# A change to a kernel

A Trainium2 kernel in Tile for eight cores. Each change is traced through the code before it is run; then its result is given, and at the end why.

## The inputs

From the reference program:

~~~python
kernel_name = 'mk_xattn_seq_d2_seqx_r4_8bc5f0'
~~~

The reference program's inputs, by name, type and shape, before any split over the cores:

~~~text
x: bfloat16 [16, 112, 256]
ctx_768: bfloat16 [16, 375, 192]
L0_xattn_ln1_g: bfloat16 [4, 256]
L0_xattn_ln1_b: bfloat16 [4, 256]
L0_xattn_w_qkv: bfloat16 [4, 256, 3072]
L0_xattn_w_sa_o: bfloat16 [4, 1024, 256]
L0_xattn_b_sa_o: bfloat16 [4, 256]
L0_xattn_ln2_g: bfloat16 [4, 256]
L0_xattn_ln2_b: bfloat16 [4, 256]
L0_xattn_w_q: bfloat16 [4, 256, 1024]
L0_xattn_w_kv: bfloat16 [4, 192, 2048]
L0_xattn_w_ca_o: bfloat16 [4, 1024, 256]
L0_xattn_b_ca_o: bfloat16 [4, 256]
L0_xattn_ln3_g: bfloat16 [4, 256]
L0_xattn_ln3_b: bfloat16 [4, 256]
L0_xattn_w_ff1: bfloat16 [4, 256, 1024]
L0_xattn_b_ff1: bfloat16 [4, 1024]
L0_xattn_w_ff2: bfloat16 [4, 1024, 256]
L0_xattn_b_ff2: bfloat16 [4, 256]
L1_xattn_W_proj: bfloat16 [192, 256]
L1_xattn_b_proj: bfloat16 [256]
L1_xattn_g_state: bfloat16 [256]
L1_xattn_beta_state: bfloat16 [256]
L1_xattn_g_input: bfloat16 [256]
L1_xattn_beta_input: bfloat16 [256]
L1_xattn_g_out: bfloat16 [256]
L1_xattn_beta_out: bfloat16 [256]
L1_xattn_W_u: bfloat16 [512, 256]
L1_xattn_b_u: bfloat16 [256]
L1_xattn_W_r: bfloat16 [512, 256]
L1_xattn_b_r: bfloat16 [256]
L1_xattn_W_n: bfloat16 [512, 256]
L1_xattn_b_n: bfloat16 [256]
~~~

## The kernel

This version passes the check below.

~~~python
import concourse.bass as bass
from concourse import mybir
from concourse.masks import make_identity
F = mybir.dt.float32
B = mybir.dt.bfloat16
AF = mybir.ActivationFunctionType
ALU = mybir.AluOpType
DEPTH, NB, N, S, D, CT, H, DH, MLP = 4, 2, 112, 375, 256, 192, 16, 64, 1024
INNER = H * DH
CH = 125
PADQ = 16
EPS = 1e-5
RLO, RHI = 1e-25, 1e25
def input_shard_spec():
    m = ("core_a", "core_b", "hbm")
    return {"x": (m, None, None), "ctx_768": (m, None, None)}
class Rot:
    def __init__(self, tiles):
        self.t, self.i = tiles, -1
    def next(self):
        self.i += 1
        return self.t[self.i % len(self.t)]
def kernel(tc, ins, outs):
    nc = tc.nc
    out = outs[0]
    L0 = lambda k: ins["L0_xattn_" + k]
    L1 = lambda k: ins["L1_xattn_" + k]
    kp = tc.sbuf_pool(name="keep", bufs=1)
    with kp as kp:
        K = {}
        with tc.sbuf_pool(name="const", bufs=1) as cp, tc.sbuf_pool(name="wp", bufs=1) as wp, \
                tc.sbuf_pool(name="wk", bufs=2) as wk, tc.psum_pool(name="ps", bufs=1) as pp:
            fast(tc, ins, L0, L1, K, kp, cp, wp, wk, pp)
        bad = nc.values_load(K["flag"][0:1, 0:1])
        with tc.If(bad != 0, preferred_fallthrough_block=False):
            with tc.sbuf_pool(name="sw", bufs=1) as wp, tc.sbuf_pool(name="sk", bufs=2) as wk, \
                    tc.psum_pool(name="sps", bufs=2) as pp:
                slow(tc, ins, L0, L1, K, wp, wk, pp)
        res, every = K["res"], K["every"]
        with tc.collective(replica_groups=[list(range(8))], shared_outs=[every[:]], sems=1) as cc:
            (recv,) = cc.sems
            cc.remote_dma_broadcast_einops(every[:], res[:].rearrange("p b d -> p (b d)"), remote_sem=recv, repeat="R p f -> S p R f")
            cc.wait_inc(recv, 16, acquire=[every[:]])
        nc.sync.dma_start(out=out.rearrange("(r b) n d -> n r b d", b=NB), in_=every[:].rearrange("p r (b d) -> p r b d", b=NB))
def fast(tc, ins, L0, L1, K, kp, cp, wp, wk, pp):
        nc = tc.nc
        def s_t():
            return pp.tile([128, 512], F, name="sc", tag="sc", bufs=3)
        def mm_t():
            return pp.tile([128, 512], F, name="ch", tag="ch", bufs=3)
        def f_t():
            return pp.tile([128, 512], F, name="fl", tag="fl", bufs=2)
        def o_t(shape, dt=F):
            return pp.tile(shape, dt, name="ch", tag="ch", bufs=3)
        ident = K["ident"] = kp.tile([128, 128], B, name="ident")
        make_identity(nc, ident[:])
        xr0 = K["xr0"] = kp.tile([N, NB, D], B, name="xr0")
        nc.sync.dma_start(out=xr0[:], in_=ins["x"].rearrange("b n d -> n b d"))
        cx = cp.tile([CH, NB, 3, CT], B, name="cx")
        for b in range(NB):
            nc.sync.dma_start(out=cx[:, b], in_=ins["ctx_768"][b].rearrange("(c p) d -> p c d", p=CH))
        rows = ["ln1_g", "ln1_b", "ln2_g", "ln2_b", "ln3_g", "ln3_b"]
        prow = cp.tile([128, 128], B, name="prow")
        nc.gpsimd.memset(prow[:], 0.0)
        pidx, r = K.setdefault("pidx", {}), 0
        for k in rows:
            nc.scalar.dma_start(out=prow[r:r + 8, :], in_=L0(k).rearrange("l (k p) -> (l k) p", p=128))
            pidx[k] = r
            r += 8
        nc.scalar.dma_start(out=prow[r:r + 32, :], in_=L0("b_ff1").rearrange("l (k p) -> (l k) p", p=128))
        pidx["b_ff1"] = r
        r += 32
        for k in ("b_proj", "g_state", "beta_state", "g_input", "beta_input", "b_r"):
            nc.scalar.dma_start(out=prow[r:r + 2, :], in_=L1(k).rearrange("(k p) -> k p", p=128))
            pidx[k] = r
            r += 2
        par = K["par"] = kp.tile([128, 128], F, name="par")
        def pcol(k, i):
            return par[:, pidx[k] + i:pidx[k] + i + 1]
        KK = {"sa_o": 8, "q": 2, "ca_o": 8, "ff1": 2, "ff2": 8}
        W = {}
        def load_qkv(l):
            W["qkv", l] = w = wp.tile([128, 2, 3 * INNER], B, name="w_qkv", bufs=2)
            src = L0("w_qkv")[l].rearrange("(k p) n -> p k n", p=128)
            for j in range(3):
                nc.sync.dma_start(out=w[:, :, j * INNER:(j + 1) * INNER], in_=src[:, :, j * INNER:(j + 1) * INNER])
        def load_kv(l):
            W["kv", l] = wkv[l % 2]
            src = L0("w_kv")[l]
            nc.sync.dma_start(out=wkv[l % 2][:, 0, :], in_=src[0:128, :])
            nc.sync.dma_start(out=wkv[l % 2][0:64, 1, :], in_=src[128:192, :])
        def load_w(nm, l):
            w = L0("w_" + nm)[l]
            W[nm, l] = wp.tile([128, KK[nm], w.shape[1]], B, name="w_" + nm)
            nc.sync.dma_start(out=W[nm, l][:], in_=w.rearrange("(k p) n -> p k n", p=128))
        used = {}
        def after(nm, l):
            used[nm, l] = used.get((nm, l), 0) + 1
            if used[nm, l] == NB and l + 1 < DEPTH:
                load_w(nm, l + 1)
        wkv = [cp.tile([128, 2, 2 * INNER], B, name=f"wkv{i}") for i in range(2)]
        for t in wkv:
            nc.vector.memset(t[64:128, 1, :], 0.0)
        load_qkv(0)
        load_kv(0)
        for nm in KK:
            load_w(nm, 0)
        load_qkv(1)
        load_kv(1)
        bias3 = K["bias3"] = {}
        for k in ("b_sa_o", "b_ca_o", "b_ff2"):
            bias3[k] = kp.tile([N, DEPTH * D], B, name="bc_" + k)
            nc.scalar.dma_start(out=bias3[k][:], in_=L0(k).rearrange("l d -> (l d)").partition_broadcast(N))
        bias1 = K["bias1"] = {}
        for k in ("g_out", "beta_out", "b_u", "b_n", "b_proj"):
            bias1[k] = kp.tile([128, D], B, name="bc1_" + k)
            nc.scalar.dma_start(out=bias1[k][:], in_=L1(k)[:].partition_broadcast(128))
        mhalf = K["mhalf"] = kp.tile([128, 1], F, name="mhalf")
        nc.gpsimd.memset(mhalf[:], -0.5)
        tp = o_t([128, 128], B)
        nc.tensor.transpose(tp[:], prow[:], ident[:])
        nc.vector.tensor_copy(par[:], tp[:])
        xs = []
        for b in range(NB):
            x = wk.tile([N, D], F, name=f"x{b}", tag=f"x{b}", bufs=2)
            nc.vector.tensor_copy(x[:], xr0[:, b])
            xs.append(x)
        ctxT = K["ctxT"] = kp.tile([128, 2, 768], B, name="ctxT")
        nc.gpsimd.memset(ctxT[:], 0.0)
        for b in range(NB):
            for c in range(3):
                t0 = b * S + c * CH
                tp = o_t([128, 256], B)
                nc.tensor.transpose(tp[:, 0:CH], cx[:, b, c, 0:128], ident[0:CH, 0:CH])
                nc.tensor.transpose(tp[0:64, 128:128 + CH], cx[:, b, c, 128:192], ident[0:CH, 0:CH])
                nc.vector.tensor_copy(ctxT[:, 0, t0:t0 + CH], tp[:, 0:CH])
                nc.scalar.copy(ctxT[0:64, 1, t0:t0 + CH], tp[0:64, 128:128 + CH])
        def rot(n, shape, name, dt=B, pad=None, ones=None):
            ts = []
            for i in range(n):
                t = cp.tile(shape, dt, name=f"{name}{i}")
                if pad is not None:
                    nc.gpsimd.memset(t[(slice(None),) + pad], 0.0)
                if ones is not None:
                    nc.gpsimd.memset(t[(slice(None),) + ones], 1.0)
                ts.append(t)
            return Rot(ts)
        hTs = [rot(3, [128, 2 * N + PADQ], f"hT{b}", pad=(slice(2 * N, None),)) for b in range(NB)]
        aTs = [rot(2, [128, 8 * N + PADQ], f"aT{b}", pad=(slice(8 * N, None),)) for b in range(NB)]
        qbs = [rot(2, [128, 16 * N], f"qb{b}", pad=(slice(None),)) for b in range(NB)]
        ks_ = [rot(1, [128, 8 * N + PADQ], f"ks{b}", pad=(slice(8 * N, None),)) for b in range(NB)]
        vss = [rot(1, [N, H, DH + 1], f"vs{b}", ones=(slice(None), slice(DH, None))) for b in range(NB)]
        e1s = [rot(3, [N, 4 * N + PADQ], f"e1{b}", pad=(slice(4 * N, None),)) for b in range(NB)]
        e2s = [rot(3, [CH, 12 * N + PADQ], f"e2{b}", pad=(slice(12 * N, None),)) for b in range(NB)]
        kTs = [cp.tile([128, 8, 384], B, name=f"kT{b}") for b in range(NB)]
        vcs = [cp.tile([CH, 3, H, DH + 1], B, name=f"vc{b}") for b in range(NB)]
        for b in range(NB):
            nc.gpsimd.memset(kTs[b][:, :, S:384], 0.0)
            nc.gpsimd.memset(vcs[b][:, :, :, DH:DH + 1], 1.0)
        def ln_stats(x):
            st = wk.tile([N, 6], F, name="st", bufs=4)
            mv = wk.tile([N, 2], F, name="mv", bufs=4)
            rs = wk.tile([N, 1], F, name="rs", bufs=4)
            nc.vector.bn_stats(st[:], x)
            nc.vector.bn_aggr(mv[:], st[:])
            nc.vector.tensor_scalar_add(mv[:, 1:2], mv[:, 1:2], EPS)
            nc.gpsimd.tensor_tensor(rs[:], mv[:, 1:2], mhalf[0:N], op=ALU.pow)
            return mv, rs
        def ln_T(b, x, g, bt, l):
            mv, rs = ln_stats(x[:])
            xn = wk.tile([N, D], B, name="xn", bufs=4)
            nc.vector.tensor_scalar(xn[:], x[:], mv[:, 0:1], rs[:], op0=ALU.subtract, op1=ALU.mult)
            return t_affine(b, xn, g, bt, l)
        def t_affine(b, xn, g, bt, l):
            hT = hTs[b].next()
            tp = o_t([128, 2, N], B)
            for k in range(2):
                nc.tensor.transpose(tp[:, k], xn[:, k * 128:(k + 1) * 128], ident[0:N, 0:N])
            for k in range(2):
                nc.vector.tensor_scalar(hT[:, k * N:(k + 1) * N], tp[:, k], pcol(g, 2 * l + k), pcol(bt, 2 * l + k),
                                        op0=ALU.mult, op1=ALU.add)
            return hT
        def ev(eng, o, i):
            if eng == "v":
                nc.vector.tensor_copy(o, i)
            else:
                nc.scalar.copy(o, i)
        def proj_T(w, hT, dst, engs, c0=0, bd=False):
            for g in range(2):
                ps = mm_t()
                for j in range(4):
                    m = g * 4 + j
                    for k in range(2):
                        nc.tensor.matmul(ps[:, j * N:(j + 1) * N], w[:, k, c0 + m * 128:c0 + (m + 1) * 128],
                                         hT[:, k * N:(k + 1) * N], start=k == 0, stop=k == 1)
                if bd:
                    d4 = dst[:, g * 8 * N:(g + 1) * 8 * N].rearrange("p (a i n) -> p a i n", i=2, n=N)
                    p3 = ps[:, 0:4 * N].rearrange("p (a n) -> p a n", n=N)
                    ev("v", d4[0:64, :, 0], p3[0:64])
                    ev("a", d4[64:128, :, 1], p3[64:128])
                else:
                    ev(engs[g % len(engs)], dst[:, g * 4 * N:(g + 1) * 4 * N], ps[:, 0:4 * N])
                yield 0.46
        def norm_group(O, attn, j, b, i):
            rc = rall[:, b, i * H + j * 4:i * H + j * 4 + 4]
            nc.vector.reciprocal(rc, O[0:N, :, DH])
            nc.vector.tensor_tensor(attn[:, j * 256:(j + 1) * 256].rearrange("p (h d) -> p h d", d=DH),
                                    O[0:N, :, 0:DH], rc.unsqueeze(2).to_broadcast([N, 4, DH]), op=ALU.mult)
        def attn_T(attn, aT, g, eng):
            tp = o_t([128, 4, N], B)
            for j in range(4):
                c = (g * 4 + j) * 128
                nc.tensor.transpose(tp[:, j], attn[:, c:c + 128], ident[0:N, 0:N])
            ev(eng, aT[:, g * 4 * N:(g + 1) * 4 * N].rearrange("p (a n) -> p a n", n=N), tp[:])
        def self_attn(b, q, kk, vs, aT, i):
            attn = wk.tile([N, INNER], B, name=f"attn{b}", bufs=2)
            for j in range(4):
                ps = s_t()
                e = e1s[b].next()
                for pl in range(2):
                    p = j * 2 + pl
                    nc.tensor.matmul(ps[:, pl * 2 * N:(pl + 1) * 2 * N], kk[:, p * N:p * N + 128],
                                     q[:, p * 2 * N:(p + 1) * 2 * N], start=True, stop=True)
                nc.scalar.activation(e[:, 0:4 * N], ps[0:N, 0:4 * N], AF.Exp, scale=0.125)
                O = o_t([128, 4, DH + 1])
                for hh in range(4):
                    nc.tensor.matmul(O[:, hh], e[:, hh * N:hh * N + 128], vs[:, j * 4 + hh], start=True, stop=True)
                norm_group(O, attn, j, b, i)
                yield 0.37
                if j % 2:
                    attn_T(attn, aT, j // 2, "a")
                    yield 0.23
        def cross_attn(b, q, kT, vc, aT, i):
            attn = wk.tile([N, INNER], B, name=f"attn{b}", bufs=2)
            for j in range(4):
                e = e2s[b].next()
                for u in range(3):
                    ps = s_t()
                    for v in range(2):
                        pl, c = (u * 2 + v) // 3, (u * 2 + v) % 3
                        p = j * 2 + pl
                        nc.tensor.matmul(ps[:, v * 2 * N:(v + 1) * 2 * N], kT[:, p, c * CH:c * CH + 128],
                                         q[:, p * 2 * N:(p + 1) * 2 * N], start=True, stop=True)
                    nc.scalar.activation(e[:, u * 4 * N:(u + 1) * 4 * N], ps[0:CH, 0:4 * N], AF.Exp, scale=0.125)
                    yield 0.23
                O = o_t([128, 4, DH + 1])
                for hh in range(4):
                    for c in range(3):
                        cc = (((hh // 2) * 3 + c) * 2 + hh % 2) * N
                        nc.tensor.matmul(O[:, hh], e[:, cc:cc + 128], vc[:, c, j * 4 + hh], start=c == 0, stop=c == 2)
                norm_group(O, attn, j, b, i)
                yield 0.4
                if j % 2:
                    attn_T(attn, aT, j // 2, "v")
                    yield 0.23
        def out_proj(aT, w, xb, b):
            ps = mm_t()
            for k in range(8):
                nc.tensor.matmul(ps[:, 0:D], aT[:, k * N:k * N + 128], w[:, k], start=k == 0, stop=k == 7)
            x = wk.tile([N, D], F, name=f"x{b}", tag=f"x{b}", bufs=2)
            nc.vector.tensor_tensor(x[:], ps[0:N, 0:D], xb[:], op=ALU.add)
            return x
        def add_bias(x, k, l):
            xb = wk.tile([N, D], F, name="xb", bufs=3)
            nc.gpsimd.tensor_tensor(xb[:], x[:], bias3[k][:, l * D:(l + 1) * D], op=ALU.add)
            return xb
        def kv_proj(l, b, w):
            kT, vc = kTs[b], vcs[b]
            for m in range(8):
                ps = f_t()
                for k in range(2):
                    nc.tensor.matmul(ps[:, 0:S], w[:, k, m * 128:(m + 1) * 128], ctxT[:, k, b * S:(b + 1) * S],
                                     start=k == 0, stop=k == 1)
                ev("a", kT[:, m, 0:S], ps[:, 0:S])
            for c in range(3):
                for hf in range(2):
                    ps = f_t()
                    for k in range(2):
                        t0 = b * S + c * CH
                        nc.tensor.matmul(ps[:], ctxT[:, k, t0:t0 + 128], w[:, k, INNER + hf * 512:INNER + (hf + 1) * 512],
                                         start=k == 0, stop=k == 1)
                    ev("v", vc[:, c, hf * 8:(hf + 1) * 8, 0:DH], ps[0:CH].rearrange("p (h d) -> p h d", d=DH))
        W1 = {}
        def load_w1():
            for k in ("W_proj", "W_u", "W_r", "W_n"):
                kk = 2 if k == "W_proj" else 4
                W1[k] = cp.tile([128, kk, D], B, name="w1_" + k)
                if k == "W_proj":
                    nc.gpsimd.memset(W1[k][:], 0.0)
                    nc.sync.dma_start(out=W1[k][:, 0], in_=L1(k)[0:128])
                    nc.sync.dma_start(out=W1[k][0:64, 1], in_=L1(k)[128:192])
                else:
                    nc.sync.dma_start(out=W1[k][:], in_=L1(k).rearrange("(k p) n -> p k n", p=128))
        def chain(b):
            x = xs[b]
            for l in range(DEPTH):
                if b == 0:
                    if 0 < l < DEPTH - 1:
                        load_qkv(l + 1)
                    if l == DEPTH - 1:
                        load_w1()
                w = W["qkv", l]
                hT = ln_T(b, x, "ln1_g", "ln1_b", l)
                xb = add_bias(x, "b_sa_o", l)
                yield 0.11
                q, kb, vs = qbs[b].next(), ks_[b].next(), vss[b].next()
                yield from proj_T(w, hT, q, "", bd=True)
                yield from proj_T(w, hT, kb, "av", c0=INNER)
                for hf in range(2):
                    ps = mm_t()
                    for k in range(2):
                        nc.tensor.matmul(ps[:], hT[:, k * N:k * N + 128], w[:, k, 2 * INNER + hf * 512:2 * INNER + (hf + 1) * 512],
                                         start=k == 0, stop=k == 1)
                    ev("v", vs[:, hf * 8:(hf + 1) * 8, 0:DH], ps[0:N].rearrange("p (h d) -> p h d", d=DH))
                    yield 0.53
                aT = aTs[b].next()
                yield from self_attn(b, q, kb, vs, aT, 2 * l)
                x = out_proj(aT, W["sa_o", l], xb, b)
                after("sa_o", l)
                yield 1.05
                kv_proj(l, b, W["kv", l])
                if b == NB - 1 and l + 2 < DEPTH:
                    load_kv(l + 2)
                hT = ln_T(b, x, "ln2_g", "ln2_b", l)
                xb = add_bias(x, "b_ca_o", l)
                yield 0.11
                q = qbs[b].next()
                yield from proj_T(W["q", l], hT, q, "", bd=True)
                after("q", l)
                aT = aTs[b].next()
                yield from cross_attn(b, q, kTs[b], vcs[b], aT, 2 * l + 1)
                x = out_proj(aT, W["ca_o", l], xb, b)
                after("ca_o", l)
                yield 1.05
                hT = ln_T(b, x, "ln3_g", "ln3_b", l)
                xb = add_bias(x, "b_ff2", l)
                yield 0.11
                gT = aTs[b].next()
                for g in range(2):
                    ps = mm_t()
                    for j in range(4):
                        m = g * 4 + j
                        for k in range(2):
                            nc.tensor.matmul(ps[:, j * N:(j + 1) * N], W["ff1", l][:, k, m * 128:(m + 1) * 128],
                                             hT[:, k * N:(k + 1) * N], start=k == 0, stop=k == 1)
                    for j in range(4):
                        m = g * 4 + j
                        nc.scalar.activation(gT[:, m * N:(m + 1) * N], ps[:, j * N:(j + 1) * N], AF.Gelu,
                                             bias=pcol("b_ff1", l * 8 + m))
                after("ff1", l)
                yield 0.94
                x = out_proj(gT, W["ff2", l], xb, b)
                after("ff2", l)
                yield 1.05
            yield from final(b, x)
        res = K["res"] = kp.tile([N, NB, D], B, name="res")
        K["every"] = kp.tile([N, 8, NB * D], B, name="every")
        NR = DEPTH * 2 * H + 1
        rall = cp.tile([N, NB, NR], F, name="rall")
        ones = cp.tile([N, 1], B, name="ones")
        nc.vector.memset(ones[:], 1.0)
        tok = [cp.tile([CH, 3, D + 1], B, name=f"tok{b}") for b in range(NB)]
        tokT = [cp.tile([128, 2, 384], B, name=f"tokT{b}") for b in range(NB)]
        def final(b, x):
            nc.gpsimd.memset(tokT[b][:, :, S:384], 0.0)
            nc.gpsimd.memset(tok[b][:, :, D:D + 1], 1.0)
            for m in range(2):
                ps = f_t()
                for k in range(2):
                    nc.tensor.matmul(ps[:, 0:S], W1["W_proj"][:, k, m * 128:(m + 1) * 128], ctxT[:, k, b * S:(b + 1) * S],
                                     start=k == 0, stop=k == 1)
                nc.vector.tensor_scalar_add(tokT[b][:, m, 0:S], ps[:, 0:S], pcol("b_proj", m))
            for c in range(3):
                ps = f_t()
                t0 = b * S + c * CH
                for k in range(2):
                    nc.tensor.matmul(ps[:, 0:D], ctxT[:, k, t0:t0 + 128], W1["W_proj"][:, k, :], start=k == 0, stop=k == 1)
                nc.vector.tensor_tensor(tok[b][:, c, 0:D], ps[0:CH, 0:D], bias1["b_proj"][0:CH], op=ALU.add)
            xh = wk.tile([N, D], B, name="xh")
            nc.vector.tensor_copy(xh[:], x[:])
            tp = o_t([128, 2, N], B)
            for k in range(2):
                nc.tensor.transpose(tp[:, k], xh[:, k * 128:(k + 1) * 128], ident[0:N, 0:N])
            xT = wk.tile([128, 2, N], B, name="xT")
            nc.vector.tensor_copy(xT[:], tp[:])
            psT = ln_T(b, x, "g_state", "beta_state", 0)
            ps = mm_t()
            for c in range(3):
                for k in range(2):
                    nc.tensor.matmul(ps[:, c * N:(c + 1) * N], tokT[b][:, k, c * CH:c * CH + 128], xT[:, k],
                                     start=k == 0, stop=k == 1)
            e = e2s[b].next()
            nc.scalar.activation(e[:, 0:3 * N], ps[0:CH, 0:3 * N], AF.Exp, scale=1.0 / 16.0)
            O = o_t([128, D + 1])
            for c in range(3):
                nc.tensor.matmul(O[:], e[:, c * N:c * N + 128], tok[b][:, c], start=c == 0, stop=c == 2)
            rc = rall[:, b, NR - 1:NR]
            nc.vector.reciprocal(rc, O[0:N, D:D + 1])
            rt = wk.tile([N, D], F, name="rt")
            nc.vector.tensor_scalar_mul(rt[:], O[0:N, 0:D], rc)
            inT = ln_T(b, rt, "g_input", "beta_input", 0)
            cat = [psT[:, 0:128], psT[:, N:N + 128], inT[:, 0:128], inT[:, N:N + 128]]
            pr = mm_t()
            for m in range(2):
                for k in range(4):
                    nc.tensor.matmul(pr[:, m * N:(m + 1) * N], W1["W_r"][:, k, m * 128:(m + 1) * 128], cat[k][:, 0:N],
                                     start=k == 0, stop=k == 3)
            pu = mm_t()
            for k in range(4):
                nc.tensor.matmul(pu[:, 0:D], cat[k], W1["W_u"][:, k], start=k == 0, stop=k == 3)
            rr = wk.tile([128, 2 * N], F, name="rr")
            hb = wk.tile([128, 2], F, name="hb")
            nc.vector.tensor_scalar_mul(hb[:], par[:, pidx["b_r"]:pidx["b_r"] + 2], 0.5)
            for m in range(2):
                nc.scalar.activation(rr[:, m * N:(m + 1) * N], pr[:, m * N:(m + 1) * N], AF.Tanh, bias=hb[:, m:m + 1], scale=0.5)
            nc.vector.tensor_scalar(rr[:], rr[:], 0.5, 0.5, op0=ALU.mult, op1=ALU.add)
            rp = hTs[b].next()
            nc.vector.tensor_tensor(rp[:, 0:2 * N], rr[:], psT[:, 0:2 * N], op=ALU.mult)
            cat2 = [rp[:, 0:128], rp[:, N:N + 128], cat[2], cat[3]]
            pn = mm_t()
            for k in range(4):
                nc.tensor.matmul(pn[:, 0:D], cat2[k], W1["W_n"][:, k], start=k == 0, stop=k == 3)
            zu = wk.tile([N, D], F, name="zu")
            nc.vector.tensor_tensor(zu[:], pu[0:N, 0:D], bias1["b_u"][0:N], op=ALU.add)
            nc.scalar.activation(zu[:], zu[:], AF.Tanh, scale=0.5)
            zn = wk.tile([N, D], F, name="zn")
            nc.vector.tensor_tensor(zn[:], pn[0:N, 0:D], bias1["b_n"][0:N], op=ALU.add)
            nc.scalar.activation(zn[:], zn[:], AF.Tanh)
            nc.vector.tensor_tensor(zn[:], zn[:], x[:], op=ALU.subtract)
            nc.vector.scalar_tensor_tensor(zn[:], zu[:], 1.0, zn[:], op0=ALU.add, op1=ALU.mult)
            nc.vector.scalar_tensor_tensor(zn[:], zn[:], 0.5, x[:], op0=ALU.mult, op1=ALU.add)
            mv, rs = ln_stats(zn[:])
            nc.vector.tensor_scalar(zn[:], zn[:], mv[:, 0:1], rs[:], op0=ALU.subtract, op1=ALU.mult)
            nc.vector.tensor_tensor(zn[:], zn[:], bias1["g_out"][0:N], op=ALU.mult)
            nc.vector.tensor_tensor(res[:, b], zn[:], bias1["beta_out"][0:N], op=ALU.add)
            yield 1.0
        gens = [chain(b) for b in range(NB)]
        vt = [0.0, 7.0]
        live = [0, 1]
        while live:
            b = min(live, key=lambda i: vt[i])
            try:
                vt[b] += next(gens[b])
            except StopIteration:
                live.remove(b)
        ok = wk.tile([N, NB * NR], F, name="ok")
        rf = rall[:].rearrange("p b r -> p (b r)")
        nc.vector.scalar_tensor_tensor(ok[:], rf, RLO, rf, op0=ALU.max, op1=ALU.is_equal)
        nc.vector.scalar_tensor_tensor(ok[:], rf, RHI, ok[:], op0=ALU.is_le, op1=ALU.mult)
        okr = wk.tile([N, 1], B, name="okr")
        nc.vector.tensor_reduce(okr[:], ok[:], axis=mybir.AxisListType.X, op=ALU.min)
        pf = o_t([128, 8])
        nc.tensor.matmul(pf[0:1, 0:1], okr[:], ones[:], start=True, stop=True)
        flag = K["flag"] = kp.tile([1, 1], mybir.dt.int32, name="flag")
        nc.vector.tensor_scalar(flag[:], pf[0:1, 0:1], N - 0.5, None, op0=ALU.is_lt)
def slow(tc, ins, L0, L1, K, wp, wk, pp):
    nc = tc.nc
    ident, par, pidx, ctxT, bias3, bias1 = (K[k] for k in ("ident", "par", "pidx", "ctxT", "bias3", "bias1"))
    AX = mybir.AxisListType.X
    def ps():
        return pp.tile([128, 512], F, name="pm", tag="pm")
    def transp(dst, src, n, m):
        t = pp.tile([128, 128], B, name="pt", tag="pt")
        nc.tensor.transpose(t[0:m, 0:n], src, ident[0:n, 0:n])
        nc.vector.tensor_copy(dst, t[0:m, 0:n])
    def load(w, kk, name):
        t = wp.tile([128, kk, w.shape[1]], B, name=name)
        if w.shape[0] % 128:
            nc.vector.memset(t[64:128, kk - 1, :], 0.0)
            for k in range(kk):
                r = min(128, w.shape[0] - k * 128)
                nc.sync.dma_start(out=t[0:r, k], in_=w[k * 128:k * 128 + r])
        else:
            nc.sync.dma_start(out=t[:], in_=w.rearrange("(k p) n -> p k n", p=128))
        return t
    def ln(x, dst):
        st = wk.tile([N, 6], F, name="st")
        mv = wk.tile([N, 2], F, name="mv")
        rs = wk.tile([N, 1], F, name="rs")
        nc.vector.bn_stats(st[:], x)
        nc.vector.bn_aggr(mv[:], st[:])
        nc.vector.tensor_scalar_add(mv[:, 1:2], mv[:, 1:2], EPS)
        nc.gpsimd.tensor_tensor(rs[:], mv[:, 1:2], K["mhalf"][0:N], op=ALU.pow)
        nc.vector.tensor_scalar(dst, x, mv[:, 0:1], rs[:], op0=ALU.subtract, op1=ALU.mult)
    def ln_T(x, g, bt, l, name):
        xn = wk.tile([N, D], B, name="xn")
        ln(x, xn[:])
        hT = wk.tile([128, 2, N], B, name=name)
        for k in range(2):
            transp(hT[:, k], xn[:, k * 128:(k + 1) * 128], N, 128)
            c, d = pidx[g] + 2 * l + k, pidx[bt] + 2 * l + k
            nc.vector.tensor_scalar(hT[:, k], hT[:, k], par[:, c:c + 1], par[:, d:d + 1], op0=ALU.mult, op1=ALU.add)
        return hT
    def mm(dst, lhs, rhs, kk):
        for k in range(kk):
            nc.tensor.matmul(dst, lhs(k), rhs(k), start=k == 0, stop=k == kk - 1)
    def soft(s, nk, scale, vfun, dst, nd):
        mx = wk.tile([N, 1], F, name="mx")
        sm = wk.tile([N, 1], F, name="sm")
        e = wk.tile([N, 384], B, name="e")
        nc.vector.tensor_reduce(mx[:], s, axis=AX, op=ALU.max)
        nc.vector.tensor_scalar_mul(mx[:], mx[:], -scale)
        nc.scalar.activation(e[:, 0:nk], s, AF.Exp, bias=mx[:], scale=scale, accum_out=sm[:])
        nc.vector.reciprocal(sm[:], sm[:])
        ch = CH if nk == S else nk
        eT = wk.tile([128, 3, N], B, name="eT")
        O = ps()
        for c in range(nk // ch):
            transp(eT[0:ch, c], e[:, c * ch:(c + 1) * ch], N, ch)
        mm(O[0:N, 0:nd], lambda c: eT[0:ch, c], vfun, nk // ch)
        nc.vector.tensor_scalar_mul(dst, O[0:N, 0:nd], sm[:])
    def attn_out(qT, kT, nk, v, w, x, bias):
        a = wk.tile([N, INNER], B, name="a")
        for h in range(H):
            o, p = (h % 2) * 64, h // 2
            s = ps()
            nc.tensor.matmul(s[0:N, 0:nk], qT[o:o + 64, p], kT[o:o + 64, p, 0:nk], start=True, stop=True)
            soft(s[0:N, 0:nk], nk, 0.125, lambda c: v[:, c, h * DH:(h + 1) * DH], a[:, h * DH:(h + 1) * DH], DH)
        aT = wk.tile([128, 8, N], B, name="aT")
        for k in range(8):
            transp(aT[:, k], a[:, k * 128:(k + 1) * 128], N, 128)
        return resid(aT, w, x, bias)
    def resid(aT, w, x, bias):
        o = ps()
        mm(o[0:N, 0:D], lambda k: aT[:, k], lambda k: w[:, k], 8)
        y = wk.tile([N, D], F, name="x", bufs=3)
        nc.vector.tensor_tensor(y[:], o[0:N, 0:D], x[:], op=ALU.add)
        nc.vector.tensor_tensor(y[:], y[:], bias, op=ALU.add)
        return y
    def proj_T(w, hT, c0, name):
        t = wk.tile([128, 8, N], B, name=name)
        for m in range(8):
            o = ps()
            mm(o[:, 0:N], lambda k: w[:, k, c0 + m * 128:c0 + (m + 1) * 128], lambda k: hT[:, k], 2)
            nc.vector.tensor_copy(t[:, m], o[:, 0:N])
        return t
    xs = []
    for b in range(NB):
        x = wk.tile([N, D], F, name="x", bufs=3)
        nc.vector.tensor_copy(x[:], K["xr0"][:, b])
        xs.append(x)
    for l in range(DEPTH):
        bl = lambda k: bias3[k][:, l * D:(l + 1) * D]
        wqkv = load(L0("w_qkv")[l], 2, "wqkv")
        wkv = load(L0("w_kv")[l], 2, "wkv")
        wl = {k: load(L0("w_" + k)[l], kk, "w" + k) for k, kk in (("sa_o", 8), ("q", 2), ("ca_o", 8), ("ff1", 2), ("ff2", 8))}
        for b in range(NB):
            x, t0 = xs[b], b * S
            hT = ln_T(x[:], "ln1_g", "ln1_b", l, "hT")
            qT = proj_T(wqkv, hT, 0, "qT")
            kT = proj_T(wqkv, hT, INNER, "kT")
            v = wk.tile([N, 1, INNER], B, name="v")
            for hf in range(2):
                o = ps()
                c0 = 2 * INNER + hf * 512
                mm(o[0:N], lambda k: hT[:, k], lambda k: wqkv[:, k, c0:c0 + 512], 2)
                nc.vector.tensor_copy(v[:, 0, hf * 512:(hf + 1) * 512], o[0:N])
            x = attn_out(qT, kT, N, v, wl["sa_o"], x, bl("b_sa_o"))
            hT = ln_T(x[:], "ln2_g", "ln2_b", l, "hT")
            qT = proj_T(wl["q"], hT, 0, "qT")
            kc = wk.tile([128, 8, S], B, name="kc", bufs=1)
            vc = wk.tile([CH, 3, INNER], B, name="vc", bufs=1)
            for m in range(8):
                o = ps()
                mm(o[:, 0:S], lambda k: wkv[:, k, m * 128:(m + 1) * 128], lambda k: ctxT[:, k, t0:t0 + S], 2)
                nc.vector.tensor_copy(kc[:, m], o[:, 0:S])
            for c in range(3):
                for hf in range(2):
                    o = ps()
                    c0 = INNER + hf * 512
                    mm(o[0:CH], lambda k: ctxT[:, k, t0 + c * CH:t0 + (c + 1) * CH], lambda k: wkv[:, k, c0:c0 + 512], 2)
                    nc.vector.tensor_copy(vc[:, c, hf * 512:(hf + 1) * 512], o[0:CH])
            x = attn_out(qT, kc, S, vc, wl["ca_o"], x, bl("b_ca_o"))
            hT = ln_T(x[:], "ln3_g", "ln3_b", l, "hT")
            gT = wk.tile([128, 8, N], B, name="gT")
            for m in range(8):
                o = ps()
                mm(o[:, 0:N], lambda k: wl["ff1"][:, k, m * 128:(m + 1) * 128], lambda k: hT[:, k], 2)
                c = pidx["b_ff1"] + l * 8 + m
                nc.scalar.activation(gT[:, m], o[:, 0:N], AF.Gelu, bias=par[:, c:c + 1])
            xs[b] = resid(gT, wl["ff2"], x, bl("b_ff2"))
    w1 = {k: load(L1(k), kk, "w1" + k) for k, kk in (("W_proj", 2), ("W_u", 4), ("W_r", 4), ("W_n", 4))}
    for b in range(NB):
        x, t0 = xs[b], b * S
        tokT = wk.tile([128, 2, S], B, name="tokT")
        tok = wk.tile([CH, 3, D], B, name="tok")
        for m in range(2):
            o = ps()
            mm(o[:, 0:S], lambda k: w1["W_proj"][:, k, m * 128:(m + 1) * 128], lambda k: ctxT[:, k, t0:t0 + S], 2)
            c = pidx["b_proj"] + m
            nc.vector.tensor_scalar_add(tokT[:, m], o[:, 0:S], par[:, c:c + 1])
        for c in range(3):
            o = ps()
            mm(o[0:CH, 0:D], lambda k: ctxT[:, k, t0 + c * CH:t0 + (c + 1) * CH], lambda k: w1["W_proj"][:, k], 2)
            nc.vector.tensor_tensor(tok[:, c], o[0:CH, 0:D], bias1["b_proj"][0:CH], op=ALU.add)
        xh = wk.tile([N, D], B, name="xh")
        nc.vector.tensor_copy(xh[:], x[:])
        xT = wk.tile([128, 2, N], B, name="xT")
        for k in range(2):
            transp(xT[:, k], xh[:, k * 128:(k + 1) * 128], N, 128)
        s = ps()
        mm(s[0:N, 0:S], lambda k: xT[:, k], lambda k: tokT[:, k], 2)
        rt = wk.tile([N, D], F, name="rt")
        soft(s[0:N, 0:S], S, 1.0 / 16.0, lambda c: tok[:, c], rt[:], D)
        psT = ln_T(x[:], "g_state", "beta_state", 0, "psT")
        inT = ln_T(rt[:], "g_input", "beta_input", 0, "inT")
        cat = lambda k: (psT if k < 2 else inT)[:, k % 2]
        rp = wk.tile([128, 2, N], B, name="rp")
        hb = wk.tile([128, 2], F, name="hb")
        nc.vector.tensor_scalar_mul(hb[:], par[:, pidx["b_r"]:pidx["b_r"] + 2], 0.5)
        for m in range(2):
            o = ps()
            mm(o[:, 0:N], lambda k: w1["W_r"][:, k, m * 128:(m + 1) * 128], cat, 4)
            r = wk.tile([128, N], F, name="r")
            nc.scalar.activation(r[:], o[:, 0:N], AF.Tanh, bias=hb[:, m:m + 1], scale=0.5)
            nc.vector.tensor_scalar(r[:], r[:], 0.5, 0.5, op0=ALU.mult, op1=ALU.add)
            nc.vector.tensor_tensor(rp[:, m], r[:], psT[:, m], op=ALU.mult)
        u = wk.tile([N, D], F, name="u")
        o = ps()
        mm(o[0:N, 0:D], cat, lambda k: w1["W_u"][:, k], 4)
        nc.vector.tensor_tensor(u[:], o[0:N, 0:D], bias1["b_u"][0:N], op=ALU.add)
        nc.scalar.activation(u[:], u[:], AF.Tanh, scale=0.5)
        z = wk.tile([N, D], F, name="z")
        o = ps()
        mm(o[0:N, 0:D], lambda k: (rp if k < 2 else inT)[:, k % 2], lambda k: w1["W_n"][:, k], 4)
        nc.vector.tensor_tensor(z[:], o[0:N, 0:D], bias1["b_n"][0:N], op=ALU.add)
        nc.scalar.activation(z[:], z[:], AF.Tanh)
        nc.vector.tensor_tensor(z[:], z[:], x[:], op=ALU.subtract)
        nc.vector.scalar_tensor_tensor(z[:], u[:], 1.0, z[:], op0=ALU.add, op1=ALU.mult)
        nc.vector.scalar_tensor_tensor(z[:], z[:], 0.5, x[:], op0=ALU.mult, op1=ALU.add)
        ln(z[:], z[:])
        nc.vector.tensor_tensor(z[:], z[:], bias1["g_out"][0:N], op=ALU.mult)
        nc.vector.tensor_tensor(K["res"][:, b], z[:], bias1["beta_out"][0:N], op=ALU.add)
~~~

## The check

Each version is built for the chip and then run in the instruction-level simulator with its race detector on. The run must end, and the outputs must be finite and agree with the reference within bounds. A version can fail by a data race, a semaphore race, a deadlock, NaN or inf, wrong values, a read of memory that it has not written, or a refusal by the build. The simulator fills memory that was never written with NaN and refuses most reads of bytes that still belong to an earlier tile. Tile gives a tile its slot at its first write; tiles of one tag take their slots in the order in which the code first writes them, while other ready work may be reordered; a deadlock over slots is found when the kernel is built. The race detector takes semaphore waits and drains, with what follows from them, as order. Queue order serves between TensorE's matmuls and transposes, except in the row-tile case below; on another engine it does not order a compute instruction's write after an earlier compute instruction's read, whatever the distance. It also counts as data races, when nothing orders them, two engines on one PSUM bank and 32-partition quadrant, reads included; two matmuls from different row tiles of one tiling mode into one bank and quadrant; and two Pool instructions in which different Q7 cores both read or both write the same 16 partitions, the cores being counted from each operand's start partition. A wait on an engine's compute instruction covers its earlier compute instructions. Most reads of SBUF or PSUM bytes last written under another tensor's name are refused, padding included.

## Change 1, to the kernel above

~~~diff
--- before.py
+++ after.py
@@ -10,6 +10,7 @@
 CH = 125
 PADQ = 16
 EPS = 1e-5
+HP, LP = 60, -200
 RLO, RHI = 1e-25, 1e25
 def input_shard_spec():
     m = ("core_a", "core_b", "hbm")
@@ -54,29 +55,36 @@
             return pp.tile(shape, dt, name="ch", tag="ch", bufs=3)
         ident = K["ident"] = kp.tile([128, 128], B, name="ident")
         make_identity(nc, ident[:])
+        mhalf = K["mhalf"] = kp.tile([128, 1], F, name="mhalf")
+        nc.gpsimd.memset(mhalf[:], -0.5)
         xr0 = K["xr0"] = kp.tile([N, NB, D], B, name="xr0")
+        cx = cp.tile([CH, NB, 3, CT], B, name="cx")
         nc.sync.dma_start(out=xr0[:], in_=ins["x"].rearrange("b n d -> n b d"))
-        cx = cp.tile([CH, NB, 3, CT], B, name="cx")
-        for b in range(NB):
-            nc.sync.dma_start(out=cx[:, b], in_=ins["ctx_768"][b].rearrange("(c p) d -> p c d", p=CH))
-        rows = ["ln1_g", "ln1_b", "ln2_g", "ln2_b", "ln3_g", "ln3_b"]
-        prow = cp.tile([128, 128], B, name="prow")
-        nc.gpsimd.memset(prow[:], 0.0)
-        pidx, r = K.setdefault("pidx", {}), 0
-        for k in rows:
-            nc.scalar.dma_start(out=prow[r:r + 8, :], in_=L0(k).rearrange("l (k p) -> (l k) p", p=128))
-            pidx[k] = r
-            r += 8
-        nc.scalar.dma_start(out=prow[r:r + 32, :], in_=L0("b_ff1").rearrange("l (k p) -> (l k) p", p=128))
-        pidx["b_ff1"] = r
-        r += 32
-        for k in ("b_proj", "g_state", "beta_state", "g_input", "beta_input", "b_r"):
-            nc.scalar.dma_start(out=prow[r:r + 2, :], in_=L1(k).rearrange("(k p) -> k p", p=128))
-            pidx[k] = r
-            r += 2
-        par = K["par"] = kp.tile([128, 128], F, name="par")
-        def pcol(k, i):
-            return par[:, pidx[k] + i:pidx[k] + i + 1]
+        nc.sync.dma_start(out=cx[:, 0], in_=ins["ctx_768"][0].rearrange("(c p) d -> p c d", p=CH))
+        lnp = [("ln1_g", 8), ("ln1_b", 8)]
+        rest = [("ln2_g", 8), ("ln2_b", 8), ("ln3_g", 8), ("ln3_b", 8), ("b_ff1", 32), ("b_proj", 2), ("g_state", 2),
+                ("beta_state", 2), ("g_input", 2), ("beta_input", 2), ("b_r", 2)]
+        pidx = {}
+        def load_rows(ks, name):
+            n = sum(c for _, c in ks)
+            prow = cp.tile([n, 128], B, name="prow" + name)
+            pt = kp.tile([128, n], F, name="par" + name)
+            r = 0
+            for k, c in ks:
+                src = L0(k).rearrange("l (k p) -> (l k) p", p=128) if c >= 8 else L1(k).rearrange("(k p) -> k p", p=128)
+                nc.sync.dma_start(out=prow[r:r + c, :], in_=src)
+                pidx[k] = (pt, r)
+                r += c
+            return prow, pt, n
+        def turn_rows(prow, pt, n):
+            tp = o_t([128, 128], B)
+            nc.tensor.transpose(tp[:, 0:n], prow[:], ident[0:n, 0:n])
+            nc.vector.tensor_copy(pt[:], tp[:, 0:n])
+        def pcol(k, i, n=1):
+            t, r = pidx[k]
+            return t[:, r + i:r + i + n]
+        K["pcol"] = pcol
+        rowsA = load_rows(lnp, "a")
         KK = {"sa_o": 8, "q": 2, "ca_o": 8, "ff1": 2, "ff2": 8}
         W = {}
         def load_qkv(l):
@@ -99,61 +107,73 @@
             if used[nm, l] == NB and l + 1 < DEPTH:
                 load_w(nm, l + 1)
         wkv = [cp.tile([128, 2, 2 * INNER], B, name=f"wkv{i}") for i in range(2)]
-        for t in wkv:
-            nc.vector.memset(t[64:128, 1, :], 0.0)
-        load_qkv(0)
-        load_kv(0)
-        for nm in KK:
-            load_w(nm, 0)
+        nc.vector.memset(wkv[0][64:128, 1, :], 0.0)
+        for hf in range(2):
+            cs = slice(hf * INNER, (hf + 1) * INNER)
+            nc.sync.dma_start(out=wkv[0][:, 0, cs], in_=L0("w_kv")[0][0:128, cs])
+            nc.sync.dma_start(out=wkv[0][0:64, 1, cs], in_=L0("w_kv")[0][128:192, cs])
+            if hf == 0:
+                load_qkv(0)
+        W["kv", 0] = wkv[0]
+        nc.sync.dma_start(out=cx[:, 1], in_=ins["ctx_768"][1].rearrange("(c p) d -> p c d", p=CH))
+        bias3 = K["bias3"] = {}
+        bias1 = K["bias1"] = {}
+        def load_bias3(k):
+            bias3[k] = kp.tile([N, DEPTH * D], B, name="bc_" + k)
+            nc.sync.dma_start(out=bias3[k][:], in_=L0(k).rearrange("l d -> (l d)").partition_broadcast(N))
+        load_w("sa_o", 0)
+        load_bias3("b_sa_o")
+        rowsB = load_rows(rest, "b")
+        load_w("q", 0)
+        load_w("ca_o", 0)
+        load_bias3("b_ca_o")
+        load_w("ff1", 0)
+        load_w("ff2", 0)
+        load_bias3("b_ff2")
         load_qkv(1)
+        nc.vector.memset(wkv[1][64:128, 1, :], 0.0)
         load_kv(1)
-        bias3 = K["bias3"] = {}
-        for k in ("b_sa_o", "b_ca_o", "b_ff2"):
-            bias3[k] = kp.tile([N, DEPTH * D], B, name="bc_" + k)
-            nc.scalar.dma_start(out=bias3[k][:], in_=L0(k).rearrange("l d -> (l d)").partition_broadcast(N))
-        bias1 = K["bias1"] = {}
         for k in ("g_out", "beta_out", "b_u", "b_n", "b_proj"):
             bias1[k] = kp.tile([128, D], B, name="bc1_" + k)
-            nc.scalar.dma_start(out=bias1[k][:], in_=L1(k)[:].partition_broadcast(128))
-        mhalf = K["mhalf"] = kp.tile([128, 1], F, name="mhalf")
-        nc.gpsimd.memset(mhalf[:], -0.5)
-        tp = o_t([128, 128], B)
-        nc.tensor.transpose(tp[:], prow[:], ident[:])
-        nc.vector.tensor_copy(par[:], tp[:])
+            nc.sync.dma_start(out=bias1[k][:], in_=L1(k)[:].partition_broadcast(128))
+        turn_rows(*rowsA)
         xs = []
         for b in range(NB):
             x = wk.tile([N, D], F, name=f"x{b}", tag=f"x{b}", bufs=2)
             nc.vector.tensor_copy(x[:], xr0[:, b])
             xs.append(x)
         ctxT = K["ctxT"] = kp.tile([128, 2, 768], B, name="ctxT")
-        nc.gpsimd.memset(ctxT[:], 0.0)
+        nc.vector.memset(ctxT[64:128, 1, :], 0.0)
         for b in range(NB):
+            nc.vector.memset(ctxT[:, :, b * 384 + S:(b + 1) * 384], 0.0)
+        def ctx_T(b):
             for c in range(3):
-                t0 = b * S + c * CH
+                t0 = b * 384 + c * CH
                 tp = o_t([128, 256], B)
                 nc.tensor.transpose(tp[:, 0:CH], cx[:, b, c, 0:128], ident[0:CH, 0:CH])
                 nc.tensor.transpose(tp[0:64, 128:128 + CH], cx[:, b, c, 128:192], ident[0:CH, 0:CH])
                 nc.vector.tensor_copy(ctxT[:, 0, t0:t0 + CH], tp[:, 0:CH])
-                nc.scalar.copy(ctxT[0:64, 1, t0:t0 + CH], tp[0:64, 128:128 + CH])
-        def rot(n, shape, name, dt=B, pad=None, ones=None):
+                nc.vector.tensor_copy(ctxT[0:64, 1, t0:t0 + CH], tp[0:64, 128:128 + CH])
+        def rot(n, shape, name, dt=B, pad=None, ones=None, eng=nc.gpsimd):
             ts = []
             for i in range(n):
                 t = cp.tile(shape, dt, name=f"{name}{i}")
                 if pad is not None:
-                    nc.gpsimd.memset(t[(slice(None),) + pad], 0.0)
+                    eng.memset(t[(slice(None),) + pad], 0.0)
                 if ones is not None:
                     nc.gpsimd.memset(t[(slice(None),) + ones], 1.0)
                 ts.append(t)
             return Rot(ts)
         hTs = [rot(3, [128, 2 * N + PADQ], f"hT{b}", pad=(slice(2 * N, None),)) for b in range(NB)]
         aTs = [rot(2, [128, 8 * N + PADQ], f"aT{b}", pad=(slice(8 * N, None),)) for b in range(NB)]
-        qbs = [rot(2, [128, 16 * N], f"qb{b}", pad=(slice(None),)) for b in range(NB)]
+        qbs = [rot(2, [128, 16 * N], f"qb{b}", pad=(slice(None),), eng=nc.vector) for b in range(NB)]
         ks_ = [rot(1, [128, 8 * N + PADQ], f"ks{b}", pad=(slice(8 * N, None),)) for b in range(NB)]
         vss = [rot(1, [N, H, DH + 1], f"vs{b}", ones=(slice(None), slice(DH, None))) for b in range(NB)]
         e1s = [rot(3, [N, 4 * N + PADQ], f"e1{b}", pad=(slice(4 * N, None),)) for b in range(NB)]
         e2s = [rot(3, [CH, 12 * N + PADQ], f"e2{b}", pad=(slice(12 * N, None),)) for b in range(NB)]
         kTs = [cp.tile([128, 8, 384], B, name=f"kT{b}") for b in range(NB)]
         vcs = [cp.tile([CH, 3, H, DH + 1], B, name=f"vc{b}") for b in range(NB)]
+        ctx_T(0)
         for b in range(NB):
             nc.gpsimd.memset(kTs[b][:, :, S:384], 0.0)
             nc.gpsimd.memset(vcs[b][:, :, :, DH:DH + 1], 1.0)
@@ -167,10 +187,11 @@
             nc.gpsimd.tensor_tensor(rs[:], mv[:, 1:2], mhalf[0:N], op=ALU.pow)
             return mv, rs
         def ln_T(b, x, g, bt, l):
-            mv, rs = ln_stats(x[:])
-            xn = wk.tile([N, D], B, name="xn", bufs=4)
-            nc.vector.tensor_scalar(xn[:], x[:], mv[:, 0:1], rs[:], op0=ALU.subtract, op1=ALU.mult)
-            return t_affine(b, xn, g, bt, l)
+            with tc.high_priority(offset=HP):
+                mv, rs = ln_stats(x[:])
+                xn = wk.tile([N, D], B, name="xn", bufs=4)
+                nc.vector.tensor_scalar(xn[:], x[:], mv[:, 0:1], rs[:], op0=ALU.subtract, op1=ALU.mult)
+                return t_affine(b, xn, g, bt, l)
         def t_affine(b, xn, g, bt, l):
             hT = hTs[b].next()
             tp = o_t([128, 2, N], B)
@@ -269,14 +290,14 @@
             for m in range(8):
                 ps = f_t()
                 for k in range(2):
-                    nc.tensor.matmul(ps[:, 0:S], w[:, k, m * 128:(m + 1) * 128], ctxT[:, k, b * S:(b + 1) * S],
+                    nc.tensor.matmul(ps[:, 0:S], w[:, k, m * 128:(m + 1) * 128], ctxT[:, k, b * 384:b * 384 + S],
                                      start=k == 0, stop=k == 1)
                 ev("a", kT[:, m, 0:S], ps[:, 0:S])
             for c in range(3):
                 for hf in range(2):
                     ps = f_t()
                     for k in range(2):
-                        t0 = b * S + c * CH
+                        t0 = b * 384 + c * CH
                         nc.tensor.matmul(ps[:], ctxT[:, k, t0:t0 + 128], w[:, k, INNER + hf * 512:INNER + (hf + 1) * 512],
                                          start=k == 0, stop=k == 1)
                     ev("v", vc[:, c, hf * 8:(hf + 1) * 8, 0:DH], ps[0:CH].rearrange("p (h d) -> p h d", d=DH))
@@ -293,6 +314,8 @@
                     nc.sync.dma_start(out=W1[k][:], in_=L1(k).rearrange("(k p) n -> p k n", p=128))
         def chain(b):
             x = xs[b]
+            if b:
+                ctx_T(b)
             for l in range(DEPTH):
                 if b == 0:
                     if 0 < l < DEPTH - 1:
@@ -302,6 +325,11 @@
                 w = W["qkv", l]
                 hT = ln_T(b, x, "ln1_g", "ln1_b", l)
                 xb = add_bias(x, "b_sa_o", l)
+                if l == 0:
+                    with tc.high_priority(offset=LP // 4):
+                        kv_proj(l, b, W["kv", l])
+                    if b:
+                        load_kv(2)
                 yield 0.11
                 q, kb, vs = qbs[b].next(), ks_[b].next(), vss[b].next()
                 yield from proj_T(w, hT, q, "", bd=True)
@@ -314,13 +342,12 @@
                     ev("v", vs[:, hf * 8:(hf + 1) * 8, 0:DH], ps[0:N].rearrange("p (h d) -> p h d", d=DH))
                     yield 0.53
                 aT = aTs[b].next()
+                if l == 0 and b == 0:
+                    turn_rows(*rowsB)
                 yield from self_attn(b, q, kb, vs, aT, 2 * l)
                 x = out_proj(aT, W["sa_o", l], xb, b)
                 after("sa_o", l)
                 yield 1.05
-                kv_proj(l, b, W["kv", l])
-                if b == NB - 1 and l + 2 < DEPTH:
-                    load_kv(l + 2)
                 hT = ln_T(b, x, "ln2_g", "ln2_b", l)
                 xb = add_bias(x, "b_ca_o", l)
                 yield 0.11
@@ -332,6 +359,11 @@
                 x = out_proj(aT, W["ca_o", l], xb, b)
                 after("ca_o", l)
                 yield 1.05
+                if l + 1 < DEPTH:
+                    with tc.high_priority(offset=LP):
+                        kv_proj(l + 1, b, W["kv", l + 1])
+                    if b == NB - 1 and l + 3 < DEPTH:
+                        load_kv(l + 3)
                 hT = ln_T(b, x, "ln3_g", "ln3_b", l)
                 xb = add_bias(x, "b_ff2", l)
                 yield 0.11
@@ -367,12 +399,12 @@
             for m in range(2):
                 ps = f_t()
                 for k in range(2):
-                    nc.tensor.matmul(ps[:, 0:S], W1["W_proj"][:, k, m * 128:(m + 1) * 128], ctxT[:, k, b * S:(b + 1) * S],
+                    nc.tensor.matmul(ps[:, 0:S], W1["W_proj"][:, k, m * 128:(m + 1) * 128], ctxT[:, k, b * 384:b * 384 + S],
                                      start=k == 0, stop=k == 1)
                 nc.vector.tensor_scalar_add(tokT[b][:, m, 0:S], ps[:, 0:S], pcol("b_proj", m))
             for c in range(3):
                 ps = f_t()
-                t0 = b * S + c * CH
+                t0 = b * 384 + c * CH
                 for k in range(2):
                     nc.tensor.matmul(ps[:, 0:D], ctxT[:, k, t0:t0 + 128], W1["W_proj"][:, k, :], start=k == 0, stop=k == 1)
                 nc.vector.tensor_tensor(tok[b][:, c, 0:D], ps[0:CH, 0:D], bias1["b_proj"][0:CH], op=ALU.add)
@@ -410,7 +442,7 @@
                 nc.tensor.matmul(pu[:, 0:D], cat[k], W1["W_u"][:, k], start=k == 0, stop=k == 3)
             rr = wk.tile([128, 2 * N], F, name="rr")
             hb = wk.tile([128, 2], F, name="hb")
-            nc.vector.tensor_scalar_mul(hb[:], par[:, pidx["b_r"]:pidx["b_r"] + 2], 0.5)
+            nc.vector.tensor_scalar_mul(hb[:], pcol("b_r", 0, 2), 0.5)
             for m in range(2):
                 nc.scalar.activation(rr[:, m * N:(m + 1) * N], pr[:, m * N:(m + 1) * N], AF.Tanh, bias=hb[:, m:m + 1], scale=0.5)
             nc.vector.tensor_scalar(rr[:], rr[:], 0.5, 0.5, op0=ALU.mult, op1=ALU.add)
@@ -455,7 +487,7 @@
         nc.vector.tensor_scalar(flag[:], pf[0:1, 0:1], N - 0.5, None, op0=ALU.is_lt)
 def slow(tc, ins, L0, L1, K, wp, wk, pp):
     nc = tc.nc
-    ident, par, pidx, ctxT, bias3, bias1 = (K[k] for k in ("ident", "par", "pidx", "ctxT", "bias3", "bias1"))
+    ident, pcol, ctxT, bias3, bias1 = (K[k] for k in ("ident", "pcol", "ctxT", "bias3", "bias1"))
     AX = mybir.AxisListType.X
     def ps():
         return pp.tile([128, 512], F, name="pm", tag="pm")
@@ -488,8 +520,7 @@
         hT = wk.tile([128, 2, N], B, name=name)
         for k in range(2):
             transp(hT[:, k], xn[:, k * 128:(k + 1) * 128], N, 128)
-            c, d = pidx[g] + 2 * l + k, pidx[bt] + 2 * l + k
-            nc.vector.tensor_scalar(hT[:, k], hT[:, k], par[:, c:c + 1], par[:, d:d + 1], op0=ALU.mult, op1=ALU.add)
+            nc.vector.tensor_scalar(hT[:, k], hT[:, k], pcol(g, 2 * l + k), pcol(bt, 2 * l + k), op0=ALU.mult, op1=ALU.add)
         return hT
     def mm(dst, lhs, rhs, kk):
         for k in range(kk):
@@ -545,7 +576,7 @@
         wkv = load(L0("w_kv")[l], 2, "wkv")
         wl = {k: load(L0("w_" + k)[l], kk, "w" + k) for k, kk in (("sa_o", 8), ("q", 2), ("ca_o", 8), ("ff1", 2), ("ff2", 8))}
         for b in range(NB):
-            x, t0 = xs[b], b * S
+            x, t0 = xs[b], b * 384
             hT = ln_T(x[:], "ln1_g", "ln1_b", l, "hT")
             qT = proj_T(wqkv, hT, 0, "qT")
             kT = proj_T(wqkv, hT, INNER, "kT")
@@ -576,19 +607,17 @@
             for m in range(8):
                 o = ps()
                 mm(o[:, 0:N], lambda k: wl["ff1"][:, k, m * 128:(m + 1) * 128], lambda k: hT[:, k], 2)
-                c = pidx["b_ff1"] + l * 8 + m
-                nc.scalar.activation(gT[:, m], o[:, 0:N], AF.Gelu, bias=par[:, c:c + 1])
+                nc.scalar.activation(gT[:, m], o[:, 0:N], AF.Gelu, bias=pcol("b_ff1", l * 8 + m))
             xs[b] = resid(gT, wl["ff2"], x, bl("b_ff2"))
     w1 = {k: load(L1(k), kk, "w1" + k) for k, kk in (("W_proj", 2), ("W_u", 4), ("W_r", 4), ("W_n", 4))}
     for b in range(NB):
-        x, t0 = xs[b], b * S
+        x, t0 = xs[b], b * 384
         tokT = wk.tile([128, 2, S], B, name="tokT")
         tok = wk.tile([CH, 3, D], B, name="tok")
         for m in range(2):
             o = ps()
             mm(o[:, 0:S], lambda k: w1["W_proj"][:, k, m * 128:(m + 1) * 128], lambda k: ctxT[:, k, t0:t0 + S], 2)
-            c = pidx["b_proj"] + m
-            nc.vector.tensor_scalar_add(tokT[:, m], o[:, 0:S], par[:, c:c + 1])
+            nc.vector.tensor_scalar_add(tokT[:, m], o[:, 0:S], pcol("b_proj", m))
         for c in range(3):
             o = ps()
             mm(o[0:CH, 0:D], lambda k: ctxT[:, k, t0 + c * CH:t0 + (c + 1) * CH], lambda k: w1["W_proj"][:, k], 2)
@@ -607,7 +636,7 @@
         cat = lambda k: (psT if k < 2 else inT)[:, k % 2]
         rp = wk.tile([128, 2, N], B, name="rp")
         hb = wk.tile([128, 2], F, name="hb")
-        nc.vector.tensor_scalar_mul(hb[:], par[:, pidx["b_r"]:pidx["b_r"] + 2], 0.5)
+        nc.vector.tensor_scalar_mul(hb[:], pcol("b_r", 0, 2), 0.5)
         for m in range(2):
             o = ps()
             mm(o[:, 0:N], lambda k: w1["W_r"][:, k, m * 128:(m + 1) * 128], cat, 4)
~~~

### Trace

1. Hunks in order.
- `HP, LP = 60, -200`: constants.
- Setup: `mhalf` and `cx` move up. `prow`/`par` become `prowa`/`para` (16 rows) and `prowb`/`parb` (76 rows), `pidx` holds (tile, row), and `K["pcol"]` is exported.
- Loads: `wkv[0]` arrives in halves, weights and biases are reordered, and all DMAs go on `nc.sync`.
- `ctxT`: stride per batch goes from 375 to 384, memsets go to VectorE, and `ctx_T(b)` is split out (tag `ch`).
- `rot` gains `eng`; `qbs` memsets go to VectorE.
- `ln_T` is wrapped in `high_priority(offset=HP)`.
- `kv_proj`, `final` and `slow` index from `b * 384`.
- `chain`: `ctx_T(1)` at its start, `kv_proj(0, b)` after the first `ln_T`, `kv_proj(l + 1, b)` after `cross_attn(l)`, new places for `load_kv`, and `turn_rows(*rowsB)` before the first self-attention.
- `slow`: `par`/`pidx` are replaced by `pcol`.

2. Parameter rows. `lnp` gives n = 16. `rest` gives 4·8 + 32 + 6·2 = 76. The `c >= 8` branch picks L0: a [4, 256] array yields 8 rows, `b_ff1` [4, 1024] yields 32. The L1 vectors of 256 yield 2. The sum of `c` equals n, so every row of `prow` is written by a DMA and no memset is needed. The transpose takes [n, 128] against `ident[0:n, 0:n]` into `tp[:, 0:n]`, with n even (16, 76), so bf16 pairs fill whole words. `pcol("b_r", 0, 2)` is two columns of `parb`, the last pair at 74:76.

3. Is `parb` read before it is written? Its first readers are the ln2 affine of chain 0, coded after `turn_rows(*rowsB)` at `l == 0 and b == 0`. Chain 1 starts once vt[0] passes 7.0. Chain 0 reaches the turn at 0.11 + 4·0.46 + 2·0.53 = 3.01. Chain 1's first reads use `para`, turned in the setup. Both names precede all their reads. `slow` reaches them through kp, which stays open. No `par[` or `pidx[` remains outside `pcol` and `load_rows`.

4. `ctxT` layout. Batch 0 covers 0:375 with pad 375:384; batch 1 covers 384:759 with pad 759:768. The pads are zeroed by `memset(ctxT[:, :, b * 384 + S:(b + 1) * 384])`. Partitions 64:128 of plane 1 are zeroed over all columns. The widest read is `t0:t0 + 128` with c = 2: 250:378 for b = 0, 634:762 for b = 1. Both end inside a pad. The middle chunk, 125:253, reads into chunk 2 of the same batch, written by the same `ctx_T(b)`. No read of batch 0 touches batch 1 columns, which is what permits `ctx_T(1)` to be late. It is coded at the top of `chain(1)`, ahead of `kv_proj(0, 1)`.

5. Were all strides changed? `kv_proj` has two, `final` has two, and `slow` has both `x, t0 = xs[b], b * 384` lines, which feed every `ctxT` slice there. `cx` is still indexed by b and c. `tokT` keeps its own 384 columns. No 375 stride remains.

6. The odd transpose: `tp[:, 0:CH]` has 125 bf16 elements. The Trainium skill (PSUM page) says an odd count zeroes the half-word after the last element, here column 125. The second transpose starts at column 128 and the copies read only 0:125 and 128:253. Both copies are now on VectorE, so two readers no longer share that bank.

7. K/V weights, by trips. `wkv[0]`: memset on 64:128 of plane 1, then column halves 0:1024 and 1024:2048 of both planes; everything is covered. `wkv[1]`: memset, then `load_kv(1)`. In time order:
- `kv_proj(0,0)` at 0 reads `wkv[0]`.
- `kv_proj(0,1)` at 7 reads `wkv[0]`, then `load_kv(2)` refills it.
- One layer to the end of cross-attention: 3.01 + 4·0.37 + 2·0.23 + 1.05 = 6.00, then 0.11 + 0.92 + 4·(0.69 + 0.4) + 0.46 + 1.05 = 6.90, so 12.90.
- `kv_proj(1,0)` at 12.9 and `kv_proj(1,1)` at 19.9 read `wkv[1]`, then `load_kv(3)`.
- A full layer is 12.9 + 0.11 + 0.94 + 1.05 = 15.0. `kv_proj(2,0)` at 27.9 finds `W["kv", 2]`; `kv_proj(3,0)` at 42.9 finds `W["kv", 3]`.
With l = 1, b = 1, `l + 3 < DEPTH` is false. With l = 3, no further projection runs. No KeyError, and each refill is coded after both readers.

8. `kTs[b]` and `vcs[b]` have one buffer. Could layer l + 1 overwrite what layer l still reads? The projection is coded after `yield from cross_attn(...)` for the same b, so the tracked write waits on those matmuls whatever the priority. The pad columns S:384 and the ones column are never written by `kv_proj`; their memsets stand before the chains.

9. Could priorities of +60, −50 and −200 produce a slot deadlock? `kv_proj` takes only tag `fl`, shared with `final`, coded later. First writes within a tag follow code order. The remaining danger is a tag that needs more than `bufs` tiles live together. For `ch`, `ctx_T` and `turn_rows` take one tile at a time and finish it before the next; no `ch` tile lives across a yield. The maximum is two of three in `final`, `pr` with `pu` and then `pu` with `pn`, with `O` and the transposes already consumed. `xb` has one live tile per chain, two of three. `w_qkv`: `load_qkv(2)` is coded at 15.0, while chain 1 last used layer 0's at about 10. Every slot wait points at earlier code, so no cycle.

10. The sync queue: `load_kv(3)` waits for the low-priority `kv_proj(1,1)`. Could a DMA behind it feed that projection? Its operands are `wkv[1]`, filled by earlier DMAs and a memset, and `ctxT`, made from memsets and the transposes of `cx`, which earlier DMAs filled. Layer weights queued behind can be late only. That is cost, not a cycle.

11. The `with` around `ln_T` encloses the pool, vector and transpose work; dependencies on x, `mv` and `rs` are data ones. The pair of transposes into `tp` write disjoint even-length columns and never accumulate, so their mutual order is immaterial.

12. Engine legality. VectorE memsets at partition 64 over 64 partitions and at 0 are ordinary SBUF writes. All Pool operands start at partition 0, so each Q7 core keeps its own 16. VectorE inputs all start in quadrant 0. The DMAs touch no PSUM; none casts, since the tiles are bf16 as before.

13. Space, bytes per partition, before the change. kp: 256 + 1024 + 512 + 6144 + 2560 + 3072 + 1024 + 8192, plus small ones, about 22,820. cp: about 112,280. wp: 24,576 + 20,480 = 45,056. wk: about 29,840. Total about 209,996 of about 212,800. The change adds 256 for a second `prow` and trades 512 for 64 + 304, net +112 before padding. It fits by more than 2 KB. PSUM is still 3 + 3 + 2 = 8 banks.

14. Whether `tc.high_priority` accepts a negative offset is decided in unprinted lines; nothing here rests on a guess.

15. Weighing: no fault was found. The riskiest new access is the late `ctx_T(1)` beside early reads for batch 0. The memset of columns `b * 384 + S:(b + 1) * 384` closes it, since reads end at 378 and 762. The next risk, the `wkv` refills, is closed by both readers standing before each `load_kv`. The forecast is a pass, with some doubt over the negative priority.

Verdict before the run: it passes the check (chance of passing: 86 in 100).

### Result

The version passed the check.

## Why change 1 passed

A near version read memory that it had not written, or went out of bounds:

~~~text
concourse.bass_interp.WorkerFailure: Worker process crashed during simulation: 1 (exit code 1), 2 (exit code 1), 3 (exit code 1), 4 (exit code 1), 5 (exit code 1), 6 (exit code 1), 7 (exit code 1), 8 (exit code 1)
Worker 1 raised RuntimeError: Attempt to read data for sbuf tensor ctxT_189 (id: 33) accessed memory that's partially uninitialized
(The other workers' errors are in this exception's `raised`, and on stderr.)
~~~

From that version to this one (the hunks that bear on the fault; 3 others are left out):

~~~diff
--- before.py
+++ after.py
@@ -145,8 +145,9 @@
         ctxT = K["ctxT"] = kp.tile([128, 2, 768], B, name="ctxT")
         nc.vector.memset(ctxT[64:128, 1, :], 0.0)
-        nc.vector.memset(ctxT[:, :, 2 * S:768], 0.0)
+        for b in range(NB):
+            nc.vector.memset(ctxT[:, :, b * 384 + S:(b + 1) * 384], 0.0)
         def ctx_T(b):
             for c in range(3):
-                t0 = b * S + c * CH
+                t0 = b * 384 + c * CH
                 tp = o_t([128, 256], B)
                 nc.tensor.transpose(tp[:, 0:CH], cx[:, b, c, 0:128], ident[0:CH, 0:CH])
@@ -290,5 +291,5 @@
                 ps = f_t()
                 for k in range(2):
-                    nc.tensor.matmul(ps[:, 0:S], w[:, k, m * 128:(m + 1) * 128], ctxT[:, k, b * S:(b + 1) * S],
+                    nc.tensor.matmul(ps[:, 0:S], w[:, k, m * 128:(m + 1) * 128], ctxT[:, k, b * 384:b * 384 + S],
                                      start=k == 0, stop=k == 1)
                 ev("a", kT[:, m, 0:S], ps[:, 0:S])
@@ -297,5 +298,5 @@
                     ps = f_t()
                     for k in range(2):
-                        t0 = b * S + c * CH
+                        t0 = b * 384 + c * CH
                         nc.tensor.matmul(ps[:], ctxT[:, k, t0:t0 + 128], w[:, k, INNER + hf * 512:INNER + (hf + 1) * 512],
                                          start=k == 0, stop=k == 1)
@@ -330,5 +331,4 @@
                     if b:
                         load_kv(2)
-                        turn_rows(*rowsB)
                 yield 0.11
                 q, kb, vs = qbs[b].next(), ks_[b].next(), vss[b].next()
@@ -343,4 +343,6 @@
                     yield 0.53
                 aT = aTs[b].next()
+                if l == 0 and b == 0:
+                    turn_rows(*rowsB)
                 yield from self_attn(b, q, kb, vs, aT, 2 * l)
                 x = out_proj(aT, W["sa_o", l], xb, b)
~~~

The easiest place to break was batch 0's K/V projection, now coded before `ctx_T(1)`. Its V matmul loads `ctxT[:, k, t0:t0 + 128]` although a chunk holds `CH` = 125 tokens. For the last chunk of batch 0, t0 is 250 and the read ends at 378, three columns past S = 375. With `t0 = b * 384 + c * CH`, those columns are padding zeroed by `nc.vector.memset(ctxT[:, :, b * 384 + S:(b + 1) * 384], 0.0)`. Batch 1 ends its widest read at 762, inside 759:768.

The near version kept `b * S`, so 375:378 were batch 1's first tokens, and its memset covered only `2 * S:768`, that is 750:768. `ctx_T(1)` stands in `chain(1)`, reached after `kv_proj(0, 0)`. The message names `ctxT_189` as partially uninitialized. It does not name the reading matmul, but in the printed code no other read of `ctxT` coded before `ctx_T(1)` passes column 375.

The rule comes from the message and the check: every byte that a matmul reads must be written first. The starting kernel was protected by `nc.gpsimd.memset(ctxT[:], 0.0)` and by transposing both batches before the chains.

The near version also turned `rowsB` in chain 1, at 7.0, while chain 0 reads `parb` at 6.00. No message shows that fault; the new position at 3.01 closes it.

On a chip. No chip run of this version is shown, and a pass in the simulator leaves that open.

The trace in hindsight. The forecast was right. Step 4 decided it: reads end at 378 and 762, inside 375:384 and 759:768, and only batch 1's reads need `ctx_T(1)`, which is coded before them. Step 3 closed the second real risk, with the turn at 3.01 before chain 0's ln2 at 6.00. The recounted layer times of 6.00, 12.90 and 15.0 and the net growth of 112 bytes before padding hold. Step 14 left the negative priority offset to unprinted lines; the pass shows that the build accepts it, and that no slot deadlock (step 9) or shortage of space (step 13) arises.

To carry over. When the fill of one batch's region is moved later, compare the full width of each padded read (128 columns for a 125-token chunk) with the region's end, and check that the columns past it are written before the first read.
